# A change to a kernel

A Trainium2 kernel in raw Bass. Each change is traced through the code before it is run; then its result is given, and at the end why.

## The inputs

From the reference program:

~~~python
kernel_name = 'mk_cond_resid_d2_seqx_r2_81a4c7'
~~~

The reference program's inputs, by name, type and shape:

~~~text
x: float32 [64, 128, 512]
itok_B_0_63: int32 [64]
itok_B_0_15: int32 [64]
L0_cond_W: float32 [64, 512, 512]
L0_cond_b: float32 [64, 512]
L1_cond_fc1_w: float32 [2048, 512]
L1_cond_fc1_b: float32 [2048]
L1_cond_fc2_w: float32 [384, 2048]
L1_cond_fc2_b: float32 [384]
L1_cond_experts_w: float32 [16, 128, 2048]
L1_cond_experts_b: float32 [16, 128]
~~~

## The kernel

This version passes the check below. Parts that the changes do not touch are left out, as marked.

~~~python
import concourse.bass as bass
from concourse import mybir
from contextlib import ExitStack
F32 = mybir.dt.float32
F32R = mybir.dt.float32r
I32 = mybir.dt.int32
ALU = mybir.AluOpType
ACT = mybir.ActivationFunctionType
P = 128
DGE_SCRATCH = 1024
def build(nc, x, cat_ids, exp_ids, l0_w, l0_b, fc1_w, fc1_b, fc2_w, fc2_b, exp_w, exp_b, out):
    B, S, D = x.shape
    HID = fc1_w.shape[0]
    SHARED = fc2_w.shape[0]
    PART = exp_w.shape[1]
    assert S == P and PART == P and D == 4 * P and SHARED + PART == D
    GB = 4
    NG = B // GB
    KD = D // P
    NC = HID // P
    assert NC == GB * KD
    NS = SHARED // P
    NQ = HID // D
    QUAD = 4
    WSLOTS = 2
    W0SLOTS = 8
    S0SLOTS = 5
    WHOLE = 0
    SPLIT = GB - WHOLE
    L0_ORDER = tuple(range(NC))
    L0_STEPS = (2, 3, 5, 7, 9, 10, 11, 12)
    PSLOTS = 2
    OWN_PREP = 6
    Q = 32
    NPREP = NC + NS * NQ
    ctx = ExitStack()
    with ctx:
        def sb(name, shape, dt=F32):
            return ctx.enter_context(nc.sbuf_tensor(name, shape, dt))
        def pb(name):
            return ctx.enter_context(nc.psum_tensor(name, [P, 512], F32))
        def sem(name):
            return ctx.enter_context(nc.semaphore(name))
        b1 = sb("b1", [P, NC])
        cats = sb("cats", [1, B], I32)
        row_sign = sb("row_sign", [P, NC])
        w1 = sb("w1", [P, 2, KD, HID], F32R)
        W2_SIZE = 2 * NC * SHARED
        RING_SIZE = 2 * 2 * (GB // 2) * (3 * P)
        w2e = sb("w2e", [P, W2_SIZE + RING_SIZE], F32R)
# ... lines 51 to 57 left out
        x_blocks = sb("x_blocks", [P, D])
        x_whole_t = sb("x_whole_t", [P, D])
        x_t = sb("x_t", [P, 2, KD, S], F32R)
        b0_all = sb("b0_all", [P, D])
        y = sb("y", [P, GB, D])
        y_t = sb("y_t", [P, 2, KD, GB, S], F32R)
        prep_raw = sb("prep_raw", [P, 2, D])
        g_raw = sb("g_raw", [P, 2, GB * S])
        h = sb("h", [P, 2, 2, GB * S], F32R)
        e_blocks = sb("e_blocks", [P, 2, GB, QUAD * P])
        e_whole = sb("e_whole", [P, GB * P])
        b0_rows = y[0:2 * GB, GB - 1, :]
        b0_high = w2e[0:2 * GB, W2_SIZE - 2 * D:W2_SIZE - D]
        b0_halves = w2e[0:2 * GB, W2_SIZE - D:W2_SIZE]
        row_of = w1[0:2 * GB, 1, KD - 1, HID - GB * P:HID]
        y_hold = w_raw[:, WSLOTS:WSLOTS + 2, :]
        y_rows = nc.dram_tensor("y_rows", (GB, P, D), F32, kind="Internal").ap()
        be_all = sb("be_all", [P, GB, PART])
        resid = sb("resid", [P, GB, D])
        exps = sb("exps", [1, B], I32)
        ps_out = [pb(f"ps_out{b}") for b in range(GB)]
        ps_h = pb("ps_h")
        ps_y = pb("ps_y")
        ps_e = pb("ps_e")
        ps_t = pb("ps_t")
        b1_in = sem("b1_in")
        b2_in = sem("b2_in")
        cats_in = sem("cats_in")
        exps_in = sem("exps_in")
        prep_in = [sem(f"prep_in{i}") for i in range(PSLOTS)]
        first_prep_in = [sem(f"first_prep_in{t}") for t in range(OWN_PREP)]
        w0_in = [sem(f"w0_in{j}") for j in range(NC)]
        w_in = [sem(f"w_in{i}") for i in range(WSLOTS)]
        y_stored = sem("y_stored")
        y_blocks_in = sem("y_blocks_in")
        x_blocks_in = sem("x_blocks_in")
        x_in = sem("x_in")
        first_x_in = [sem(f"first_x_in{b}") for b in range(GB)]
        b0_in = sem("b0_in")
        b0_rows_in = sem("b0_rows_in")
        be_in = sem("be_in")
        e_in = [sem(f"e_in{i}") for i in range(2)]
        out_stored = sem("out_stored")
        ident_zeroed = sem("ident_zeroed")
        ident_ready = sem("ident_ready")
        b0_high_ready = sem("b0_high_ready")
        row_of_zeroed = sem("row_of_zeroed")
        row_of_high = sem("row_of_high")
        row_of_ready = sem("row_of_ready")
        row_sign_set = sem("row_sign_set")
        row_sign_ready = sem("row_sign_ready")
        b0_ready = sem("b0_ready")
        xb_ready = sem("xb_ready")
        resid_ready = sem("resid_ready")
        prep_turned = sem("prep_turned")
        x_turned = sem("x_turned")
        y_turned = sem("y_turned")
        e_turned = sem("e_turned")
# ... lines 116 to 119 left out
        w_hi = sem("w_hi")
        x_hi = sem("x_hi")
        y_hi = sem("y_hi")
        e_hi = sem("e_hi")
        gelu_done = sem("gelu_done")
        prep_lo = sem("prep_lo")
        w_lo = sem("w_lo")
        x_lo = sem("x_lo")
# ... lines 128 to 134 left out
        def after(eng, s, value):
            if not (isinstance(value, int) and value <= 0):
                eng.wait_ge(s, value)
        def first(G):
            return isinstance(G, int) and G == 0
        def fc2_tiles(q):
            return [("fc2", NS - 1, q)] + [("fc2", n, q) for n in range(NS - 1)]
        PREP = ([("fc1", m) for m in range(2)] + fc2_tiles(0) + [("fc1", m) for m in range(2, 6)] + fc2_tiles(1)
                + [("fc1", m) for m in range(6, 10)] + fc2_tiles(2) + [("fc1", m) for m in range(10, 14)]
                + fc2_tiles(3) + [("fc1", m) for m in range(14, NC)])
        PREP_FIRST = 7
        PREP_RATE = 2
        assert len(PREP) == NPREP and NPREP - PREP_FIRST <= PREP_RATE * (NC - 1)
        def prep_in_step(g, c, n):
            t = PREP_FIRST + PREP_RATE * (c - 1) + n
            return t if first(g) and c > 0 and t < NPREP else None
        def prep_count(*tile):
            return PREP.index(tile) + 1
        def prep_bank(t):
            return ps_out[t % GB] if t < PREP_FIRST else ps_t
        def prep_tile(t):
            if t < OWN_PREP:
                return (prep_raw[:, 0, :], prep_raw[:, 1, :], be_all[:, :, :].rearrange("p b n -> p (b n)"), b0_all[:, :],
                        g_raw[:, 1, :], x_raw[:, :])[t]
            return prep_raw[:, t % PSLOTS, :]
        def prep_earlier(t):
            return [u for u in range(OWN_PREP, t) if u % PSLOTS == t % PSLOTS]
        def prep_later(u):
            return [t for t in range(OWN_PREP + PSLOTS, NPREP) if max(prep_earlier(t)) == u]
        def prep_dst(t, half):
            if PREP[t][0] == "fc1":
                m = PREP[t][1]
                return w1[:, half, :, m * P:(m + 1) * P]
            _, n, q = PREP[t]
            return w2[:, half, 4 * q:4 * q + 4, n * P:(n + 1) * P]
        def every_fourth(whole, k):
            return whole.rearrange("p (m k) -> p k m", k=KD)[:, k]
        def prep_src(t):
            if PREP[t][0] == "fc1":
                m = PREP[t][1]
                return fc1_w.rearrange("(u p c) d -> u c p d", u=NC // QUAD, c=QUAD)[m // QUAD, m % QUAD]
            _, n, q = PREP[t]
            return fc2_w[n * P:(n + 1) * P, q * QUAD * P:(q + 1) * QUAD * P]
        def experts_of(slot, half):
            return ring[:, slot, half, :, 0:3:2, :]
        def fc2_columns(c, slot, half, b):
            shared = (half * NC + c) * SHARED
            second = W2_SIZE + ((slot * 2 + half) * (GB // 2) + b // 2) * 3 * P + (b % 2) * P
            return bass.AP(w2e, shared, [[W2_SIZE + RING_SIZE, P], [second - shared, 2], [1, 2 * P]])
        def experts_arrived(g, quad):
            return 16 * GB * (P // Q) * (g * (NC // QUAD // 2) + quad // 2 + 1)
        def h_bank(c):
            return ps_h if c % 2 else ps_e
        def l0_count(G, j):
            return L0_ORDER.index(j) + 1 if first(G) else G * NC + j + 1
        def whole(G, b):
            return first(G) and b >= SPLIT
        def x_lows(G, b):
            return min(b + 1, SPLIT) if first(G) else G * GB + b + 1 - WHOLE
        def w_lows(G, j):
            return min(j + 1, SPLIT * KD) if first(G) else G * NC + j + 1 - WHOLE * KD
        def x_whole(G):
            return four(ps_t if first(G) else x_whole_t)
        def x_halves(G, b):
            return h[:, 1, :, :].rearrange("p w (k s) -> p w k s", k=KD) if first(G) and b % 2 else x_t
        def l0_bank(G, b):
            return ps_h if first(G) and b % 2 else ps_y
        def y_bank(b):
            return ps_y if b == GB - 1 else ps_e
        def y_whole(G, b):
            if first(G):
                return four(y_bank(b))
            return four((y_hold[:, 0, :], y_hold[:, 1, :], x_whole_t[:, :], ps_t)[b])
        def w_slot(G, j):
            if first(G) and j % W0SLOTS >= WSLOTS + 2:
                return e_blocks[:, 1, j % W0SLOTS - WSLOTS - 2, :]
            return w_raw[:, j % (W0SLOTS if first(G) else WSLOTS), :]
        def split_slot(G, j):
            if first(G) and j % S0SLOTS >= 2:
                at = W2_SIZE + (j % S0SLOTS - 2) * 2 * D
                return w2e[:, at:at + 2 * D].rearrange("p (w n) -> p w n", w=2)
            return w_split[:, j % (S0SLOTS if first(G) else 2), :, :]
        def slices_in(c):
            return [2 * p + i for p, step in enumerate(L0_STEPS) if step == c for i in range(2)]
        def begun_in(c):
            return [b for b in range(GB) if L0_STEPS[2 * b] == c]
        def summed_in(c):
            return [b for b in range(GB) if L0_STEPS[2 * b + 1] == c]
        def four(bank):
            return bank[:, :].rearrange("p (k n) -> p k n", k=4)
        def groups(eng, body):
            body(0, True)
            with eng.Fori(1, NG - 1) as g:
                body(g, True)
            body(NG - 1, False)
        block = ctx.enter_context(nc.Block())
        def load_prep(eng, t):
            if t < OWN_PREP:
                eng.dma_start(prep_tile(t), prep_src(t)).then_inc(first_prep_in[t], 16)
                return
            eng.wait_ge(prep_turned, t % PSLOTS + 1 if t < OWN_PREP + PSLOTS else max(prep_earlier(t)) + 1)
            eng.dma_start(prep_tile(t), prep_src(t)).then_inc(prep_in[t % PSLOTS], 16)
        @block.sync
        def _(sp):
            def index(table, position, count):
                return sp.value_load(table[0:1, bass.ds(position, 1)], min_val=0, max_val=count - 1)
            def load_x(G, b):
                after(sp, y_ready, G * GB + b)
                sp.dma_start(x_raw[:, :], x[bass.ds(G * GB + b, 1), :, :].rearrange("o s d -> (o s) d"))\
                  .then_inc(x_in, 16)
            def load_first_x(b):
                sp.dma_start(resid[:, b, :], x[b, :, :]).then_inc(first_x_in[b], 16)
            def load_x_blocks(G, b):
                if b == 0:
                    after(sp, y_turned, G * GB)
                elif b == 1:
                    after(sp, x_turned, G * GB + 1)
                else:
                    after(sp, y_turned, G * GB + b - 1)
                for i in range(P // Q):
                    src = x[bass.ds(G * GB + b, 1), :, :].rearrange("o (j q) (i n) -> i q (o j) n", q=Q, n=P)[i]
                    sp.dma_start(x_blocks[i * Q:(i + 1) * Q, :].rearrange("q (j n) -> q j n", n=P), src)\
                      .then_inc(x_blocks_in, 16)
            def load_first_w(j):
                after(sp, w_lo, w_lows(0, j - W0SLOTS))
                src = l0_w[bass.ds(first_cats[j // KD], 1), :, :].rearrange("o (p k) n -> k (o p) n", k=KD)[j % KD]
                sp.dma_start(w_slot(0, j), src).then_inc(w0_in[j], 16)
            def load_w(G, j, cat):
                if j < WSLOTS and first(G - 1):
                    sp.wait_ge(l0_done, NC)
                else:
                    after(sp, w_lo, w_lows(G, j - WSLOTS))
                src = l0_w[bass.ds(cat, 1), :, :].rearrange("o (p k) n -> k (o p) n", k=KD)[j % KD]
                sp.dma_start(w_slot(G, j), src).then_inc(w_in[j % WSLOTS], 16)
            def load_b0(G, b, cat):
                after(sp, xb_ready, (G - 1) * GB + b)
                if first(G - 1) and b == 0:
                    sp.wait_ge(prep_turned, OWN_PREP)
                sp.dma_start(b0_all[:, :], l0_b[bass.ds(cat, 1), :].to_broadcast([P, D])).then_inc(b0_in, 16)
            def category(G, b):
                return index(cats, G * GB + b, l0_w.shape[0])
            def load_l0_in(G, c):
# ... lines 277 to 286 left out
                for b, step in ((0, 0), (1, L0_STEPS[0]), (2, L0_STEPS[1] + 3), (3, L0_STEPS[3] + 3)):
                    if c == step:
                        load_x_blocks(G, b)
            def load_experts(g, quad, idx, batches, blocks=range(P // Q)):
                after(sp, e_turned, g * NC + QUAD * (quad - 1))
                if first(g) and quad == 1:
                    sp.wait_ge(l0_done, NC)
                for b in batches:
                    for i in blocks:
                        src = exp_w[bass.ds(idx[b], 1), :, :]\
                            .rearrange("o (j q) (u i n) -> u i q (o j) n", q=Q, i=P // Q, n=P)[quad, i]
                        sp.dma_start(e_blocks[i * Q:(i + 1) * Q, quad % 2, b, :].rearrange("q (j n) -> q j n", n=P), src)\
                          .then_inc(e_in[quad % 2], 16)
            def load_expert_bias(g, idx):
                after(sp, resid_ready, g * GB)
                if first(g):
                    sp.wait_ge(prep_turned, OWN_PREP)
                for b in range(GB):
                    sp.dma_start(be_all[:, b, :], exp_b[bass.ds(idx[b], 1), :].to_broadcast([P, PART]))\
                      .then_inc(be_in, 16)
            def store(g):
                for b in range(GB):
                    after(sp, out_ready, g * GB + b + 1)
                    sp.dma_start(out[bass.ds(g * GB + b, 1), :, :].rearrange("o s d -> (o s) d"), resid[:, b, :])\
                      .then_inc(out_stored, 16)
            def load_b0_row(b):
                sp.dma_start(b0_rows[b:2 * GB:GB, :], l0_b[bass.ds(first_cats[b], 1), :].to_broadcast([2, D]))\
                  .then_inc(b0_rows_in, 16)
            sp.dma_start(cats[:, :], cat_ids.rearrange("(o n) -> o n", o=1)).then_inc(cats_in, 16)
            sp.dma_start(exps[:, :], exp_ids.rearrange("(o n) -> o n", o=1)).then_inc(exps_in, 16)
            sp.wait_ge(cats_in, 16)
            first_cats = [category(0, 0)]
            load_first_w(0)
            load_first_w(1)
            for b in range(GB):
                if b > 0:
                    first_cats.append(category(0, b))
                load_b0_row(b)
            for j in range(2, 6):
                load_first_w(j)
            load_first_x(2)
            for j in range(6, 9):
                load_first_w(j)
            load_prep(sp, 0)
            load_first_w(9)
            load_first_w(10)
            load_first_x(3)
            sp.wait_ge(exps_in, 16)
            first_experts = [index(exps, b, exp_w.shape[0]) for b in range(GB)]
            for j in range(11, NC):
                load_first_w(j)
                if j < NC - 1:
                    load_experts(0, 0, first_experts, [0], [j - 11])
            for t in range(1, QUAD):
                load_prep(sp, t)
                load_experts(0, 0, first_experts, [t])
            for t in range(QUAD, OWN_PREP + PSLOTS):
                load_prep(sp, t)
            def body(g, more):
                for c in range(NC):
                    if more:
                        load_l0_in(g + 1, c)
                    if c == 0:
                        idx = first_experts if first(g) else [index(exps, g * GB + b, exp_w.shape[0]) for b in range(GB)]
                    b, quad = (c + 1) % GB, (c + 1) // QUAD + 1
                    if quad < NC // QUAD:
                        load_experts(g, quad, idx, [0, 1] if c == 0 else [b])
                    elif more and quad == NC // QUAD:
                        if b == 0:
                            next_idx = [index(exps, (g + 1) * GB + i, exp_w.shape[0]) for i in range(GB)]
                            load_expert_bias(g + 1, next_idx)
                        load_experts(g + 1, 0, next_idx, [b])
                    if c == 0 and not first(g):
                        store(g - 1)
                    if first(g) and c == 1:
                        sp.dma_start(b2_all[:, :], fc2_b.rearrange("(o n) -> o n", o=1).to_broadcast([P, SHARED]))\
                          .then_inc(b2_in, 16)
                        load_expert_bias(0, first_experts)
                if not more:
                    store(g)
            groups(sp, body)
            sp.wait_ge(out_stored, 16 * B)
        @block.gpsimd
        def _(pool):
            nc.gpsimd.memset(ident[:, :], 0.0).then_inc(ident_zeroed, 1)
            pool.wait_ge(ident_zeroed, 1)
            nc.gpsimd.affine_select(out=ident[:, :], in_=ident[:, :], compare_op=ALU.not_equal, fill=1.0,
                                    base=0, pattern=[[-1, P]], channel_multiplier=1).then_inc(ident_ready, 1)
            nc.gpsimd.memset(row_of.bitcast(F32), 0.0).then_inc(row_of_zeroed, 1)
            nc.gpsimd.memset(row_sign[0:2 * GB, 0:1], -1.0).then_inc(row_sign_set, 1)
            pool.wait_ge(row_of_zeroed, 1)
            for n, done in enumerate((row_of_high, row_of_ready)):
                if n == 1:
                    pool.wait_ge(row_of_high, 1)
                nc.gpsimd.affine_select(out=row_of.rearrange("p (b m) -> p b m", b=GB),
                                        in_=row_of.bitcast(F32).rearrange("p (b m) -> p b m", b=GB),
                                        compare_op=ALU.not_equal, fill=1.0, base=-n * GB,
                                        pattern=[[-1, GB], [0, P]], channel_multiplier=1).then_inc(done, 1)
            pool.wait_ge(row_sign_set, 1)
            nc.gpsimd.memset(row_sign[0:GB, 0:1], 0.0).then_inc(row_sign_ready, 1)
            pool.wait_ge(row_sign_ready, 1)
            pool.wait_ge(b0_rows_in, 16 * GB)
            nc.gpsimd.tensor_scalar(b0_high, b0_rows, row_sign[0:2 * GB, 0:1], None, ALU.mult).then_inc(b0_high_ready, 1)
            pool.wait_ge(b0_high_ready, 1)
            nc.gpsimd.tensor_tensor(b0_halves, b0_high.bitcast(F32), b0_rows, ALU.add).then_inc(b0_ready, 1)
        @block.scalar
        def _(act):
            def w_high(G, j):
                if first(G):
                    act.wait_ge(w0_in[j], 16)
                else:
                    after(act, w_in[j % WSLOTS], 16 * ((G - 1) * (NC // WSLOTS) + j // WSLOTS + 1))
                if not first(G):
                    after(act, l0_done, l0_count(G, j - 2))
                elif j >= S0SLOTS:
                    act.wait_ge(l0_done, l0_count(0, j - S0SLOTS))
                nc.scalar.copy(split_slot(G, j)[:, 0, :], w_slot(G, j)).then_inc(w_hi, 1)
            def x_high(G, b):
                after(act, x_turned, G * GB + b + 1)
                after(act, l0_done, G * NC + (b - 1 if first(G) else b) * KD)
                dst = four(x_whole_t) if whole(G, b) else x_halves(G, b)[:, 0, :, :]
                nc.scalar.copy(dst, x_whole(G)).then_inc(x_hi, 1)
            def y_high(G, b):
                after(act, y_turned, G * GB + b + 1)
                after(act, fc1_done, G * NC)
                nc.scalar.copy(y_t[:, 0, :, b, :], y_whole(G, b)).then_inc(y_hi, 1)
            def store_y(G, b):
                after(act, y_ready, G * GB + b + 1)
                act.dma_start(y_rows[b, :, :], y[:, b, :]).then_inc(y_stored, 16)
            def load_y_blocks(G, b):
                after(act, y_stored, 16 * ((G - 1) * GB + b + 1))
                if b + 1 < GB:
                    after(act, x_turned, G * GB + b + 2)
                else:
                    after(act, y_turned, G * GB + b)
                for i in range(P // Q):
                    src = y_rows[b, :, :].rearrange("(j q) (i n) -> i q j n", q=Q, n=P)[i]
                    act.dma_start(x_blocks[i * Q:(i + 1) * Q, :].rearrange("q (j n) -> q j n", n=P), src)\
                       .then_inc(y_blocks_in, 16)
            def e_high(g, c):
                after(act, e_turned, g * NC + c + 1)
                after(act, fc2_done, (g * NC + c - 1) * GB)
                nc.scalar.copy(experts_of(c % 2, 0), e_whole[:, :].rearrange("p (q v n) -> p q v n", q=GB // 2, v=2))\
                    .then_inc(e_hi, 1)
            def prep_high(t):
                if t is None:
                    return
                act.wait_ge(prep_turned, t + 1)
                nc.scalar.copy(prep_dst(t, 0), four(prep_bank(t))).then_inc(prep_hi, 1)
                for u in prep_later(t):
                    load_prep(act, u)
            def gelu(g, c):
                after(act, fc1_done, g * NC + c + 1)
                after(act, h_lo, g * NC + c - 1)
                nc.scalar.activation(g_raw[:, c % 2, :], h_bank(c)[:, :], ACT.Gelu, bias=b1[:, c:c + 1])\
                    .then_inc(gelu_done, 1)
            for b in range(2):
                act.dma_start(resid[:, b, :], x[b, :, :]).then_inc(first_x_in[b], 16)
            act.dma_start(b1[:, :].rearrange("p (u c) -> p u c", c=QUAD), fc1_b.rearrange("(u p c) -> p u c", p=P, c=QUAD))\
               .then_inc(b1_in, 16)
            act.wait_ge(ident_ready, 1)
            nc.scalar.activation(g_raw[:, 0, 0:1], ident[:, 0:1], ACT.Gelu)
            x_high(0, 0)
# ... lines 450 to 469 left out
            w_high(0, 15)
            prep_high(1)
            y_high(0, 3)
            prep_high(2)
            prep_high(3)
            prep_high(4)
            prep_high(5)
            act.wait_ge(b1_in, 16)
            def body(g, more):
                for c in range(NC):
                    if more:
                        for j in slices_in(c):
                            w_high(g + 1, j)
                        for b in begun_in(c):
                            x_high(g + 1, b)
                    e_high(g, c)
                    if more:
                        for b in summed_in(c - 1):
                            store_y(g + 1, b)
                        for b in summed_in(c - 2):
                            load_y_blocks(g + 1, b)
                    gelu(g, c)
                    if first(g) and c == 0:
                        prep_high(6)
                    for n in range(PREP_RATE):
                        prep_high(prep_in_step(g, c, n))
                if more:
                    for b in range(GB):
                        y_high(g + 1, b)
            groups(act, body)
        @block.vector
        def _(dve):
            def split_of(whole_t):
                return whole_t.rearrange("p (k j q) -> p k j q", k=KD, q=Q)
            def blocks_of(blocks):
                return blocks.rearrange("p (j r k) -> p k j r", k=KD, r=Q)
            def minus(dst, whole, high):
                return nc.vector.tensor_tensor(dst, whole, high.bitcast(F32), ALU.subtract)
            def prep_low(t):
                if t is None:
                    return
                dve.wait_ge(prep_hi, t + 1)
                minus(prep_dst(t, 1), four(prep_bank(t)), prep_dst(t, 0)).then_inc(prep_lo, 1)
            def w_low(G, j):
                after(dve, w_hi, w_lows(G, j))
                minus(split_slot(G, j)[:, 1, :], w_slot(G, j), split_slot(G, j)[:, 0, :]).then_inc(w_lo, 1)
            def turn_x(G, b):
                after(dve, x_blocks_in, 16 * (P // Q) * ((G - 1) * GB + b + 1))
                after(dve, x_lo, x_lows(G, b) - 1)
                nc.vector.transpose(split_of(x_whole_t[:, :]), blocks_of(x_blocks[:, :])).then_inc(x_turned, 1)
            def x_low(G, b):
                after(dve, x_hi, G * GB + b + 1)
                minus(x_halves(G, b)[:, 1, :, :], x_whole(G), x_halves(G, b)[:, 0, :, :]).then_inc(x_lo, 1)
            def y_low(G, b):
                after(dve, y_hi, G * GB + b + 1)
                minus(y_t[:, 1, :, b, :], y_whole(G, b), y_t[:, 0, :, b, :]).then_inc(y_lo, 1)
            def turn_y(G, b):
                after(dve, y_blocks_in, 16 * (P // Q) * ((G - 1) * GB + b + 1))
                dst = (y_hold[:, 0, :], y_hold[:, 1, :], x_whole_t[:, :], ps_t[:, :])[b]
                nc.vector.transpose(split_of(dst), blocks_of(x_blocks[:, :])).then_inc(y_turned, 1)
            def y_sum(G, b):
                after(dve, l0_done, l0_count(G, b * KD + KD - 1))
                if not first(G):
                    after(dve, xb_ready, (G - 1) * GB + b + 1)
                after(dve, resid_ready, (G - 1) * GB + b + 1)
                nc.vector.tensor_tensor(y[:, b, :], l0_bank(G, b)[:, :], resid[:, b, :] if first(G) else x_raw[:, :], ALU.add)\
                    .then_inc(y_ready, 1)
            def add_b0(G, b):
                after(dve, x_in, 16 * ((G - 1) * GB + b + 1))
                after(dve, b0_in, 16 * ((G - 1) * GB + b + 1))
                nc.vector.tensor_tensor(x_raw[:, :], x_raw[:, :], b0_all[:, :], ALU.add).then_inc(xb_ready, 1)
            def add_out_bias(G, b):
                after(dve, y_ready, G * GB + b + 1)
                after(dve, out_stored, G * GB * 16)
                if first(G) and b == 0:
                    dve.wait_ge(x_turned, GB)
                    dve.wait_ge(b2_in, 16)
                if b == 0:
                    after(dve, be_in, (G + 1) * GB * 16)
                nc.vector.tensor_tensor(resid[:, b, 0:SHARED], y[:, b, 0:SHARED], b2_all[:, :], ALU.add)
                nc.vector.tensor_tensor(resid[:, b, SHARED:D], y[:, b, SHARED:D], be_all[:, b, :], ALU.add)\
                    .then_inc(resid_ready, 1)
            def turn_e(g, c):
                if c % QUAD == 0:
                    quad = c // QUAD
                    after(dve, e_in[quad % 2], experts_arrived(g, quad))
                after(dve, e_lo, g * NC + c)
                src = e_blocks[:, (c // QUAD) % 2, :, :].rearrange("p b (j r c) -> p c (b j) r", c=QUAD, r=Q)[:, c % QUAD]
                nc.vector.transpose(e_whole[:, :].rearrange("p (a q) -> p a q", q=Q), src).then_inc(e_turned, 1)
            def e_low(g, c):
                after(dve, e_hi, g * NC + c + 1)
                minus(experts_of(c % 2, 1), e_whole[:, :].rearrange("p (q v n) -> p q v n", q=GB // 2, v=2),
                      experts_of(c % 2, 0)).then_inc(e_lo, 1)
            def copy_last(g, c):
                after(dve, fc2_done, (g * NC + c - 1) * GB)
                if first(g) and c % 4 == 0:
                    dve.wait_ge(prep_lo, prep_count("fc2", NS - 1, c // 4))
                nc.vector.tensor_copy(ring[:, c % 2, :, :, 1, :],
                                      w2[:, :, c, SHARED - P:].unsqueeze(2).to_broadcast([P, 2, GB // 2, P]))\
                    .then_inc(last_ready, 1)
            def h_high(g, c):
                after(dve, gelu_done, g * NC + c + 1)
                after(dve, fc2_done, (g * NC + c - 1) * GB)
                nc.vector.tensor_copy(h[:, c % 2, 0, :], g_raw[:, c % 2, :]).then_inc(h_hi, 1)
            def h_low(g, c):
                after(dve, h_hi, g * NC + c + 1)
                minus(h[:, c % 2, 1, :], g_raw[:, c % 2, :], h[:, c % 2, 0, :]).then_inc(h_lo, 1)
            def result(g, b):
                after(dve, fc2_done, (g * NC + NC - 1) * GB + b + 1)
                after(dve, resid_ready, g * GB + b + 1)
                moves = [(0, 0, D)] if b % 2 else [(0, 0, 2 * P), (2 * P, 3 * P, P), (3 * P, 2 * P, P)]
                for at, bank_at, n in moves:
                    last = nc.vector.tensor_tensor(resid[:, b, at:at + n], ps_out[b][:, bank_at:bank_at + n],
                                                   resid[:, b, at:at + n], ALU.add)
                last.then_inc(out_ready, 1)
            x_low(0, 0)
            w_low(0, 0)
            w_low(0, 1)
            x_low(0, 1)
            for j in range(2, 5):
                w_low(0, j)
            y_sum(0, 0)
# ... lines 592 to 609 left out
            w_low(0, 15)
            prep_low(1)
            y_sum(0, 3)
            y_low(0, 3)
            prep_low(2)
            prep_low(3)
            turn_e(0, 0)
            prep_low(4)
            prep_low(5)
            def body(g, more):
                for c in range(NC):
                    if more:
                        for j in slices_in(c):
                            w_low(g + 1, j)
                        for b in begun_in(c):
                            x_low(g + 1, b)
                    copy_last(g, c)
                    if c == 0 and not first(g):
                        for b in range(GB):
                            result(g - 1, b)
                    e_low(g, c)
                    h_high(g, c)
                    if first(g) and c == 0:
                        prep_low(6)
                    prep_low(prep_in_step(g, c, 0))
                    h_low(g, c)
                    if c + 1 < NC:
                        turn_e(g, c + 1)
                    prep_low(prep_in_step(g, c, 1))
                    for b in range(GB):
                        if c == 2 * b + 2:
                            add_out_bias(g, b)
                    if more:
                        if c == L0_STEPS[0] - 1:
                            turn_x(g + 1, 0)
                        for b in summed_in(c - 2):
                            turn_y(g + 1, b)
                        for b in summed_in(c):
                            if b + 1 < GB:
                                turn_x(g + 1, b + 1)
                            add_b0(g + 1, b)
                            y_sum(g + 1, b)
                if more:
                    for b in range(GB):
                        y_low(g + 1, b)
                    turn_e(g + 1, 0)
            groups(dve, body)
            for b in range(GB):
                result(NG - 1, b)
        @block.tensor
        def _(pe):
            def turn(bank, tiles):
                for n, tile in enumerate(tiles):
                    last = nc.tensor.transpose(bank[:, n * P:(n + 1) * P], tile, ident[:, :])
                return last
            def turn_x(b):
                pe.wait_ge(first_x_in[b], 16)
                if b > 0:
                    pe.wait_ge(x_lo, x_lows(0, b - 1))
                turn(ps_t, [every_fourth(resid[:, b, :], k) for k in range(KD)]).then_inc(x_turned, 1)
            def turn_y(b):
                pe.wait_ge(y_ready, b + 1)
                after(pe, y_lo, b)
                turn(y_bank(b), [every_fourth(y[:, b, :], k) for k in range(KD)])\
                    .then_inc(y_turned, 1)
            def turn_prep(t):
                if t is None:
                    return
                if t < OWN_PREP:
                    pe.wait_ge(first_prep_in[t], 16)
                else:
                    pe.wait_ge(prep_in[t % PSLOTS], 16 * (len(prep_earlier(t)) + 1))
                if t < PREP_FIRST:
                    after(pe, prep_lo, t - 3)
                else:
                    pe.wait_ge(prep_lo, t)
                turn(prep_bank(t), [every_fourth(prep_tile(t), k) for k in range(KD)]).then_inc(prep_turned, 1)
            def l0_slice(G, j):
                b, k = j // KD, j % KD
                if k == 0:
                    if whole(G, b):
                        pe.wait_ge(x_hi, b + 1)
                    else:
                        after(pe, x_lo, x_lows(G, b))
                    after(pe, y_ready, G * GB + (b - 1 if first(G) else b))
                if whole(G, b):
                    pe.wait_ge(w0_in[j], 16)
                else:
                    after(pe, w_lo, w_lows(G, j))
                if first(G) and k == KD - 1:
                    pe.wait_ge(b0_ready, 1)
                    pe.wait_ge(row_of_ready, 1)
                    nc.tensor.matmul(l0_bank(G, b)[:, :], row_of[:, b * P:(b + 1) * P], b0_halves, start=False, stop=False)
                if whole(G, b):
                    last = nc.tensor.matmul(l0_bank(G, b)[:, :], four(x_whole_t)[:, k, :], w_slot(G, j),
                                            start=k == 0, stop=k == KD - 1)
                else:
                    for n, (a, w) in enumerate(((0, 0), (0, 1), (1, 0))):
                        last = nc.tensor.matmul(l0_bank(G, b)[:, :], x_halves(G, b)[:, a, k, :], split_slot(G, j)[:, w, :],
                                                start=(k == 0 and n == 0), stop=(k == KD - 1 and n == 2))
                last.then_inc(l0_done, 1)
            def fc1_part(c, at, end, tiles):
                for k in tiles:
                    for n, (a, w) in enumerate(((0, 0), (1, 0), (0, 1))):
                        last = nc.tensor.matmul(h_bank(c)[:, at * S:end * S], w1[:, w, k, c * P:(c + 1) * P],
                                                y_t[:, a, k, at:end, :].rearrange("p b s -> p (b s)"),
                                                start=(k == 0 and n == 0), stop=(k == KD - 1 and n == 2))
                return last
            def fc1_ahead(c, tiles):
                pe.wait_ge(y_lo, GB - 1)
                if c == 1:
                    pe.wait_ge(y_ready, GB)
                pe.wait_ge(prep_lo, prep_count("fc1", c))
                fc1_part(c, 0, GB - 1, tiles)
            def fc1(g, c):
                if c == 0:
                    after(pe, y_lo, (g + 1) * GB)
                if first(g):
                    pe.wait_ge(prep_lo, prep_count("fc1", c))
                after(pe, gelu_done, g * NC + c - 1)
                fc1_part(c, GB - 1 if first(g) and c < 2 else 0, GB, range(KD)).then_inc(fc1_done, 1)
            def fc2(g, c):
                after(pe, h_lo, g * NC + c + 1)
                after(pe, e_lo, g * NC + c + 1)
                after(pe, last_ready, g * NC + c + 1)
                if first(g) and c % 4 == 0:
                    pe.wait_ge(prep_lo, prep_count("fc2", NS - 2, c // 4))
                for b in range(GB):
                    if c == 0:
                        after(pe, out_ready, (g - 1) * GB + b + 1)
                    for n, (a, w) in enumerate(((0, 0), (0, 1), (1, 0))):
                        last = nc.tensor.matmul(ps_out[b][:, :], h[:, c % 2, a, b * S:(b + 1) * S],
                                                fc2_columns(c, c % 2, w, b),
                                                start=(c == 0 and n == 0), stop=(c == NC - 1 and n == 2))
                    last.then_inc(fc2_done, 1)
            def keep_busy(n):
                for _ in range(n):
                    nc.tensor.matmul(ps_h[:, 0:P], ident[:, :], ident[:, :], start=True, stop=True)
            pe.wait_ge(ident_ready, 1)
            keep_busy(12)
            turn_x(0)
            keep_busy(6)
            turn_x(1)
            keep_busy(8)
            for j in range(5):
                l0_slice(0, j)
            turn_y(0)
            l0_slice(0, 5)
            l0_slice(0, 6)
            turn_x(2)
# ... lines 760 to 780 left out
            def body(g, more):
                for c in range(NC):
                    fc1(g, c)
                    if first(g) and c == 0:
                        turn_prep(5)
                        turn_prep(6)
                    turn_prep(prep_in_step(g, c, 0))
                    if c >= 1:
                        fc2(g, c - 1)
                    turn_prep(prep_in_step(g, c, 1))
                    if more:
                        for j in slices_in(c):
                            l0_slice(g + 1, j)
                fc2(g, NC - 1)
            groups(pe, body)
_INS = ["x", "itok_B_0_63", "itok_B_0_15", "L0_cond_W", "L0_cond_b", "L1_cond_fc1_w", "L1_cond_fc1_b",
        "L1_cond_fc2_w", "L1_cond_fc2_b", "L1_cond_experts_w", "L1_cond_experts_b"]
def kernel(**inputs):
# ... lines 799 to 803 left out
    for name in _INS:
        a = np.ascontiguousarray(inputs[name])
        arrays[f"in_{name}"] = a
        args.append(nc.dram_tensor(f"in_{name}", a.shape, mybir.dt.from_np(a.dtype), kind="ExternalInput").ap())
    result = nc.dram_tensor("out_0", arrays["in_x"].shape, F32, kind="ExternalOutput").ap()
# ... lines 809 to 812 left out
~~~

## The check

Each version is built for the chip and then run in the instruction-level simulator with its race detector on. The run must end, and the outputs must be finite and agree with the reference within bounds. A version can fail by a data race, a semaphore race, a deadlock, NaN or inf, wrong values, a read of memory that it has not written, or a refusal by the build. The simulator fills memory that was never written with NaN and refuses most reads of bytes that still belong to an earlier tile.

## Change 1, to the kernel above

~~~diff
--- before.py
+++ after.py
@@ -66,10 +66,15 @@
         h = sb("h", [P, 2, 2, GB * S], F32R)
         e_blocks = sb("e_blocks", [P, 2, GB, QUAD * P])
         e_whole = sb("e_whole", [P, GB * P])
-        b0_rows = y[0:2 * GB, GB - 1, :]
-        b0_high = w2e[0:2 * GB, W2_SIZE - 2 * D:W2_SIZE - D]
-        b0_halves = w2e[0:2 * GB, W2_SIZE - D:W2_SIZE]
-        row_of = w1[0:2 * GB, 1, KD - 1, HID - GB * P:HID]
+        NCAT = l0_w.shape[0]
+        assert 2 * NCAT == P
+        b0_table = y[:, GB - 1, :]
+        b0_high = w2e[:, W2_SIZE - 2 * D:W2_SIZE - D]
+        b0_halves = w2e[:, W2_SIZE - D:W2_SIZE]
+        row_of = w1[:, 1, KD - 1, HID - GB * P:HID]
+        half_sign = row_sign[:, 0:1]
+        category_no = row_sign[:, 4:5].bitcast(I32)
+        first_cats_all = row_sign[:, 8:8 + GB].bitcast(I32)
         y_hold = w_raw[:, WSLOTS:WSLOTS + 2, :]
         y_rows = nc.dram_tensor("y_rows", (GB, P, D), F32, kind="Internal").ap()
         be_all = sb("be_all", [P, GB, PART])
@@ -94,18 +99,17 @@
         x_in = sem("x_in")
         first_x_in = [sem(f"first_x_in{b}") for b in range(GB)]
         b0_in = sem("b0_in")
-        b0_rows_in = sem("b0_rows_in")
+        b0_table_in = sem("b0_table_in")
+        first_cats_in = sem("first_cats_in")
         be_in = sem("be_in")
         e_in = [sem(f"e_in{i}") for i in range(2)]
         out_stored = sem("out_stored")
         ident_zeroed = sem("ident_zeroed")
         ident_ready = sem("ident_ready")
         b0_high_ready = sem("b0_high_ready")
-        row_of_zeroed = sem("row_of_zeroed")
-        row_of_high = sem("row_of_high")
         row_of_ready = sem("row_of_ready")
-        row_sign_set = sem("row_sign_set")
-        row_sign_ready = sem("row_sign_ready")
+        category_no_ready = sem("category_no_ready")
+        half_sign_ready = sem("half_sign_ready")
         b0_ready = sem("b0_ready")
         xb_ready = sem("xb_ready")
         resid_ready = sem("resid_ready")
@@ -144,14 +148,16 @@
                 + fc2_tiles(3) + [("fc1", m) for m in range(14, NC)])
         PREP_FIRST = 7
         PREP_RATE = 2
-        assert len(PREP) == NPREP and NPREP - PREP_FIRST <= PREP_RATE * (NC - 1)
+        assert len(PREP) == NPREP and NPREP - PREP_FIRST <= PREP_RATE * (NC - 2)
         def prep_in_step(g, c, n):
-            t = PREP_FIRST + PREP_RATE * (c - 1) + n
-            return t if first(g) and c > 0 and t < NPREP else None
+            t = PREP_FIRST + PREP_RATE * (c - 2) + n
+            return t if first(g) and c > 1 and t < NPREP else None
         def prep_count(*tile):
             return PREP.index(tile) + 1
         def prep_bank(t):
-            return ps_out[t % GB] if t < PREP_FIRST else ps_t
+            return ps_out[t % GB] if t < 5 else ps_y if t == 6 else ps_t
+        def x_bank(b):
+            return ps_out[GB - 1] if b % 2 else ps_t
         def prep_tile(t):
             if t < OWN_PREP:
                 return (prep_raw[:, 0, :], prep_raw[:, 1, :], be_all[:, :, :].rearrange("p b n -> p (b n)"), b0_all[:, :],
@@ -193,8 +199,8 @@
             return min(b + 1, SPLIT) if first(G) else G * GB + b + 1 - WHOLE
         def w_lows(G, j):
             return min(j + 1, SPLIT * KD) if first(G) else G * NC + j + 1 - WHOLE * KD
-        def x_whole(G):
-            return four(ps_t if first(G) else x_whole_t)
+        def x_whole(G, b):
+            return four(x_bank(b) if first(G) else x_whole_t)
         def x_halves(G, b):
             return h[:, 1, :, :].rearrange("p w (k s) -> p w k s", k=KD) if first(G) and b % 2 else x_t
         def l0_bank(G, b):
@@ -309,38 +315,33 @@
                     after(sp, out_ready, g * GB + b + 1)
                     sp.dma_start(out[bass.ds(g * GB + b, 1), :, :].rearrange("o s d -> (o s) d"), resid[:, b, :])\
                       .then_inc(out_stored, 16)
-            def load_b0_row(b):
-                sp.dma_start(b0_rows[b:2 * GB:GB, :], l0_b[bass.ds(first_cats[b], 1), :].to_broadcast([2, D]))\
-                  .then_inc(b0_rows_in, 16)
             sp.dma_start(cats[:, :], cat_ids.rearrange("(o n) -> o n", o=1)).then_inc(cats_in, 16)
+            sp.dma_start(first_cats_all, cat_ids[0:GB].rearrange("(o n) -> o n", o=1).to_broadcast([P, GB]))\
+              .then_inc(first_cats_in, 16)
+            for at in (0, NCAT):
+                sp.dma_start(b0_table[at:at + NCAT, :], l0_b[:, :]).then_inc(b0_table_in, 16)
             sp.dma_start(exps[:, :], exp_ids.rearrange("(o n) -> o n", o=1)).then_inc(exps_in, 16)
             sp.wait_ge(cats_in, 16)
-            first_cats = [category(0, 0)]
-            load_first_w(0)
-            load_first_w(1)
+            first_cats = []
+            for j in range(NC):
+                if j % KD == 0:
+                    first_cats.append(category(0, j // KD))
+                load_first_w(j)
+                if j == 7:
+                    load_first_x(2)
+                if j == 9:
+                    load_prep(sp, 0)
+                if j == 11:
+                    load_first_x(3)
+            load_prep(sp, 1)
+            sp.wait_ge(exps_in, 16)
+            first_experts = []
             for b in range(GB):
+                first_experts.append(index(exps, b, exp_w.shape[0]))
+                load_experts(0, 0, first_experts, [b])
                 if b > 0:
-                    first_cats.append(category(0, b))
-                load_b0_row(b)
-            for j in range(2, 6):
-                load_first_w(j)
-            load_first_x(2)
-            for j in range(6, 9):
-                load_first_w(j)
-            load_prep(sp, 0)
-            load_first_w(9)
-            load_first_w(10)
-            load_first_x(3)
-            sp.wait_ge(exps_in, 16)
-            first_experts = [index(exps, b, exp_w.shape[0]) for b in range(GB)]
-            for j in range(11, NC):
-                load_first_w(j)
-                if j < NC - 1:
-                    load_experts(0, 0, first_experts, [0], [j - 11])
-            for t in range(1, QUAD):
-                load_prep(sp, t)
-                load_experts(0, 0, first_experts, [t])
-            for t in range(QUAD, OWN_PREP + PSLOTS):
+                    load_prep(sp, b + 1)
+            for t in range(QUAD + 1, OWN_PREP + PSLOTS):
                 load_prep(sp, t)
             def body(g, more):
                 for c in range(NC):
@@ -372,23 +373,16 @@
             pool.wait_ge(ident_zeroed, 1)
             nc.gpsimd.affine_select(out=ident[:, :], in_=ident[:, :], compare_op=ALU.not_equal, fill=1.0,
                                     base=0, pattern=[[-1, P]], channel_multiplier=1).then_inc(ident_ready, 1)
-            nc.gpsimd.memset(row_of.bitcast(F32), 0.0).then_inc(row_of_zeroed, 1)
-            nc.gpsimd.memset(row_sign[0:2 * GB, 0:1], -1.0).then_inc(row_sign_set, 1)
-            pool.wait_ge(row_of_zeroed, 1)
-            for n, done in enumerate((row_of_high, row_of_ready)):
-                if n == 1:
-                    pool.wait_ge(row_of_high, 1)
-                nc.gpsimd.affine_select(out=row_of.rearrange("p (b m) -> p b m", b=GB),
-                                        in_=row_of.bitcast(F32).rearrange("p (b m) -> p b m", b=GB),
-                                        compare_op=ALU.not_equal, fill=1.0, base=-n * GB,
-                                        pattern=[[-1, GB], [0, P]], channel_multiplier=1).then_inc(done, 1)
-            pool.wait_ge(row_sign_set, 1)
-            nc.gpsimd.memset(row_sign[0:GB, 0:1], 0.0).then_inc(row_sign_ready, 1)
-            pool.wait_ge(row_sign_ready, 1)
-            pool.wait_ge(b0_rows_in, 16 * GB)
-            nc.gpsimd.tensor_scalar(b0_high, b0_rows, row_sign[0:2 * GB, 0:1], None, ALU.mult).then_inc(b0_high_ready, 1)
+            nc.gpsimd.iota(category_no[0:NCAT, :], pattern=[[0, 1]], base=0, channel_multiplier=1)
+            nc.gpsimd.iota(category_no[NCAT:P, :], pattern=[[0, 1]], base=0, channel_multiplier=1)\
+                .then_inc(category_no_ready, 1)
+            nc.gpsimd.memset(half_sign[0:NCAT, :], 0.0)
+            nc.gpsimd.memset(half_sign[NCAT:P, :], -1.0).then_inc(half_sign_ready, 1)
+            pool.wait_ge(half_sign_ready, 1)
+            pool.wait_ge(b0_table_in, 32)
+            nc.gpsimd.tensor_scalar(b0_high, b0_table, half_sign, None, ALU.mult).then_inc(b0_high_ready, 1)
             pool.wait_ge(b0_high_ready, 1)
-            nc.gpsimd.tensor_tensor(b0_halves, b0_high.bitcast(F32), b0_rows, ALU.add).then_inc(b0_ready, 1)
+            nc.gpsimd.tensor_tensor(b0_halves, b0_high.bitcast(F32), b0_table, ALU.add).then_inc(b0_ready, 1)
         @block.scalar
         def _(act):
             def w_high(G, j):
@@ -405,7 +399,7 @@
                 after(act, x_turned, G * GB + b + 1)
                 after(act, l0_done, G * NC + (b - 1 if first(G) else b) * KD)
                 dst = four(x_whole_t) if whole(G, b) else x_halves(G, b)[:, 0, :, :]
-                nc.scalar.copy(dst, x_whole(G)).then_inc(x_hi, 1)
+                nc.scalar.copy(dst, x_whole(G, b)).then_inc(x_hi, 1)
             def y_high(G, b):
                 after(act, y_turned, G * GB + b + 1)
                 after(act, fc1_done, G * NC)
@@ -473,7 +467,6 @@
             prep_high(2)
             prep_high(3)
             prep_high(4)
-            prep_high(5)
             act.wait_ge(b1_in, 16)
             def body(g, more):
                 for c in range(NC):
@@ -490,6 +483,7 @@
                             load_y_blocks(g + 1, b)
                     gelu(g, c)
                     if first(g) and c == 0:
+                        prep_high(5)
                         prep_high(6)
                     for n in range(PREP_RATE):
                         prep_high(prep_in_step(g, c, n))
@@ -519,7 +513,7 @@
                 nc.vector.transpose(split_of(x_whole_t[:, :]), blocks_of(x_blocks[:, :])).then_inc(x_turned, 1)
             def x_low(G, b):
                 after(dve, x_hi, G * GB + b + 1)
-                minus(x_halves(G, b)[:, 1, :, :], x_whole(G), x_halves(G, b)[:, 0, :, :]).then_inc(x_lo, 1)
+                minus(x_halves(G, b)[:, 1, :, :], x_whole(G, b), x_halves(G, b)[:, 0, :, :]).then_inc(x_lo, 1)
             def y_low(G, b):
                 after(dve, y_hi, G * GB + b + 1)
                 minus(y_t[:, 1, :, b, :], y_whole(G, b), y_t[:, 0, :, b, :]).then_inc(y_lo, 1)
@@ -582,6 +576,11 @@
                     last = nc.vector.tensor_tensor(resid[:, b, at:at + n], ps_out[b][:, bank_at:bank_at + n],
                                                    resid[:, b, at:at + n], ALU.add)
                 last.then_inc(out_ready, 1)
+            dve.wait_ge(category_no_ready, 1)
+            dve.wait_ge(first_cats_in, 16)
+            nc.vector.tensor_tensor(row_of.rearrange("p (b m) -> p b m", b=GB),
+                                    first_cats_all.unsqueeze(2).to_broadcast([P, GB, P]),
+                                    category_no.unsqueeze(2).to_broadcast([P, GB, P]), ALU.is_equal).then_inc(row_of_ready, 1)
             x_low(0, 0)
             w_low(0, 0)
             w_low(0, 1)
@@ -615,7 +614,6 @@
             prep_low(3)
             turn_e(0, 0)
             prep_low(4)
-            prep_low(5)
             def body(g, more):
                 for c in range(NC):
                     if more:
@@ -629,10 +627,11 @@
                             result(g - 1, b)
                     e_low(g, c)
                     h_high(g, c)
-                    if first(g) and c == 0:
-                        prep_low(6)
                     prep_low(prep_in_step(g, c, 0))
                     h_low(g, c)
+                    if first(g) and c == 0:
+                        prep_low(5)
+                        prep_low(6)
                     if c + 1 < NC:
                         turn_e(g, c + 1)
                     prep_low(prep_in_step(g, c, 1))
@@ -664,9 +663,9 @@
                 return last
             def turn_x(b):
                 pe.wait_ge(first_x_in[b], 16)
-                if b > 0:
+                if b > 1:
                     pe.wait_ge(x_lo, x_lows(0, b - 1))
-                turn(ps_t, [every_fourth(resid[:, b, :], k) for k in range(KD)]).then_inc(x_turned, 1)
+                turn(x_bank(b), [every_fourth(resid[:, b, :], k) for k in range(KD)]).then_inc(x_turned, 1)
             def turn_y(b):
                 pe.wait_ge(y_ready, b + 1)
                 after(pe, y_lo, b)
@@ -679,9 +678,11 @@
                     pe.wait_ge(first_prep_in[t], 16)
                 else:
                     pe.wait_ge(prep_in[t % PSLOTS], 16 * (len(prep_earlier(t)) + 1))
-                if t < PREP_FIRST:
-                    after(pe, prep_lo, t - 3)
-                else:
+                if t == GB - 1:
+                    pe.wait_ge(x_lo, GB)
+                elif t == GB:
+                    pe.wait_ge(prep_lo, 1)
+                elif t >= PREP_FIRST:
                     pe.wait_ge(prep_lo, t)
                 turn(prep_bank(t), [every_fourth(prep_tile(t), k) for k in range(KD)]).then_inc(prep_turned, 1)
             def l0_slice(G, j):
@@ -746,11 +747,11 @@
                 for _ in range(n):
                     nc.tensor.matmul(ps_h[:, 0:P], ident[:, :], ident[:, :], start=True, stop=True)
             pe.wait_ge(ident_ready, 1)
-            keep_busy(12)
+            keep_busy(6)
             turn_x(0)
-            keep_busy(6)
+            keep_busy(1)
             turn_x(1)
-            keep_busy(8)
+            keep_busy(4)
             for j in range(5):
                 l0_slice(0, j)
             turn_y(0)
~~~

### Trace

**1. The hunks.**
- Views: `b0_table`, `b0_high`, `b0_halves` and `row_of` grow from 8 to 128 partitions. `half_sign`, `category_no` and `first_cats_all` are columns 0, 4 and 8–11 of `row_sign`.
- Semaphores: new are `b0_table_in`, `first_cats_in`, `category_no_ready`, `half_sign_ready`; five old ones go.
- `prep_in_step` starts at c=2. `prep_bank`: t0–4 `ps_out`, t5 `ps_t`, t6 `ps_y`. `x_bank`: odd b in `ps_out[3]`.
- `x_whole` takes b.
- SP: bias table and category broadcast loaded; first loads reordered.
- Pool: two iotas, two memsets, bias split over 128 rows.
- ScalarE: `prep_high(5)` moves behind `gelu(0,0)`.
- VectorE: `is_equal` builds `row_of`; `prep_low(5)`, `prep_low(6)` move behind `h_low(0,0)`.
- - PE: changed waits in `turn_x` and `turn_prep`; fewer `keep_busy`.

Parts of the three prologues, `load_l0_in` and `kernel` are left out.

**2. Sizes.** NC=16, D=512, HID=2048, SHARED=384, NS=3, NQ=4, NPREP=28. The input `itok_B_0_63` points to NCAT=64, so `2 * NCAT == P` holds. The assert reads 21 ≤ 28. No tensor is added.

**3. Bias value.** Rows 0–63 have sign 0: `b0_high`=0 and `b0_halves` is the rounded bias. Rows 64–127 have sign −1: `b0_halves` is bias minus its rounded value. With `category_no[p]` = p mod 64, `row_of[p,b,:]` is 1 at p=cat and p=cat+64, and the K=128 matmul adds high plus low. Is the second iota counted from its own first partition? The Trainium skill does not say. Were it absolute, rows 64–127 would never match and only the rounding remainder of the bias would be lost.

**4. First reads of new names.**
- `b0_table`: two DMAs give 32, and Pool waits `b0_table_in, 32`, the full count.
- `first_cats_all`: an I32 view filled from `cat_ids`, the source that also fills the I32 `cats`, so no cast arises on SP. VectorE waits 16.
- `row_of`: all 128×512 written by `is_equal`; PE waits `row_of_ready`.
- The three `row_sign` views lie at bytes 0, 16 and 32–47, disjoint.
- `category_no` and `half_sign`: each has two writers on disjoint partitions, with the increment on the second only. The Trainium skill, GPSIMD Engine Reference, warns that consecutive Pool instructions are no barrier between cores. It also states that each core starts the next instruction after finishing its share of the previous one, and that completion needs all eight cores. The second increment therefore follows every core's share of the first. Both readers wait on that increment.
- - Of the removed waits, `row_of_zeroed`, `row_of_high` and `row_sign_set` guarded removed instructions; `row_sign_ready` and `b0_rows_in` guarded the bias `tensor_scalar`, which now waits `half_sign_ready` and `b0_table_in`.

**5. Legality.** `is_equal` has two SBUF inputs starting at partition 0, with small int32 values exact in fp32, and an F32R output of 0 or 1. Pool touches only SBUF, at partitions 0 and 64.

**6. Wider aliases.** `y[:,3,:]` is next written by `y_sum(0,3)` after `l0_done` 16; slice 15 waited `b0_ready`. `row_of` lies in `w1` for m=12–15 (t21, 22, 26, 27). The bias halves lie in the last 1024 columns of `w2` (q=3, t23–25). Those writes wait on `prep_hi`, then `prep_turned`, incremented by PE transposes issued after every first-group `l0_slice` matmul. The Trainium skill, TensorE page, states that matmuls complete in program order, which orders these overwrites.

**7. Banks.**
- `turn_x(1)` writes fresh `ps_out[3]` while readers work on `ps_t`: different banks, so the dropped wait is not needed.
- `turn_x(2)` into `ps_t` waits `x_lo` 2; `turn_x(3)` into `ps_out[3]` waits 3. Each `x_low` waited `x_hi`, so the ScalarE read is covered.
- t3 into `ps_out[3]` waits `x_lo, GB`; t4 into `ps_out[0]` waits `prep_lo, 1`.
- t5 into `ps_t` has no wait of its own. The last readers are those of x(2), and `x_lo` 4 was already awaited for t3.
- t6 into `ps_y`: this is `y_bank(3)`, and `fc1(0,0)` just before waits `y_lo` 4.
- Can `l0_slice(1,0)` at c=2 overwrite `ps_y` under t6's readers? `turn_prep(7)` precedes it in that step with `pe.wait_ge(prep_lo, t)` = 7, which covers t5 and t6.
- `fc2(0,0)` writes all `ps_out` after `prep_count("fc2",1,0)`=5, exactly t0–4.
- `turn_y(1,3)` writes `ps_t` at c=14. t27 is read at c=12 before `y_sum(1,3)` in VectorE's FIFO queue, and that sum feeds `y_blocks_in` through `store_y`.

**8. Later prep against its consumers.** PREP: t0,1 fc1 0,1; t2–4 q0; t5–8 fc1 2–5; t9–11 q1; t12–15 fc1 6–9; t16–18 q2; t19–22 fc1 10–13; t23–25 q3; t26,27 fc1 14,15. Step c turns 7+2(c−2) and the next one.
- `fc1(4)` needs t7 (c=2); `fc1(6)` t12 (c=4); `fc1(10)` t19 (c=8); `fc1(14)` t26 (c=11); `fc1(15)` t27 (c=12).
- `copy_last(4)` needs t9 (c=3); 8 needs t16 (c=6); 12 needs t23 (c=10).
- `fc2(4)`, issued at step 5, needs t11 (c=4); `fc2(8)` t18 (c=7); `fc2(12)` t25 (c=11).

Every producer sits in an earlier step; the smallest margin is one step.

**9. Cycles at c=0–2.** PE runs `fc1(0,0)`, then t5 (needs `first_prep_in[5]`) and t6 (needs `prep_in[0]` 16, loaded after `prep_turned` 1). ScalarE runs `gelu(0,0)`, then highs 5 and 6, then loads t8. VectorE runs `h_low(0,0)`, then lows 5 and 6. `fc1(0,1)` needs `prep_lo` 2, `fc2(0,0)` needs 5, `fc1(0,2)` needs 6. At c=2, t7 needs `prep_lo` 7 from c=0. t8 needs `prep_lo` 8 and `prep_in[0]` 32; `prep_low(7)` follows `h_high(0,2)`, which needs only `gelu_done` 3 and `fc2_done` 4. Counts rise in t order on all three engines, and no wait points back.

**10. SP order.** `load_first_w(8)` waits `w_lo` 1, j=11 waits 4, j=15 waits 8. x(2) is issued before the first such wait. Prep 0 follows j=9 and x(3) follows j=11; `w_low(0,0..3)` are printed near the top of VectorE's stream, behind its waits on `category_no_ready` and `first_cats_in`, and need w0–3 and x(0), x(1). Prep 1 follows j=15 as it did. Preps issued: 0, 1, then 2–4 in the b loop, then 5–7. Experts: 4×4×16=256, equal to `experts_arrived(0,0)`. They land in `e_blocks[:,0]`, while `w_slot` borrows slot 1. `idx[b]` is appended before use.

**11. Weighing.** No fault certain on every schedule was found. The riskiest new access is the unwaited transpose of t6 into `ps_y` and its reuse by `l0_slice(1,0)`, closed by `after(pe, y_lo, (g + 1) * GB)` and `pe.wait_ge(prep_lo, t)`. Lesser risks are the Pool pairs with one increment and the build's view of int32 inputs with an F32R output. The version is expected to pass.

Verdict before the run: it passes the check (chance of passing: 77 in 100).

### Result

The version failed with a data race.

~~~text
RaceCondition: Serialization hazard (Pool instruction with Q7 core 4 writing SBUF partitions 64-79 then Pool instruction with Q7 core 0 writing SBUF partitions 64-79): the earlier instruction is Pool instruction #7 and engine Pool is only synchronized with Pool instructions through #5 when the current instruction issues; two Q7 cores both reading, or both writing, the same 16 SBUF partitions at the same time can corrupt data and hang the Pool engine (seen on trn2 hardware). Make the Pool engine wait for the earlier instruction's completion before it issues the current one.
Earlier instruction:
I-2050 :  PL TensorScalarAffineSelect out=[dt.float32@ident_set:[[128, 128], [1, 128]]] in=[R[Pool_val_1065353216_2051], dt.float32@ident_set:[[128, 128], [1, 128]]] base=0 pattern=[[-1, 128]] channel_multiplier=1 compare_op=AluOpType.not_equal fill_value=nan  update:S[ident_ready]++1
Current instruction:
I-2054 :  PL Iota out=[dt.int32@row_sign_set+1028:[[16, 64], [1, 1]]] pattern=[[0, 1]] base=0 channel_multiplier=1  update:S[category_no_ready]++1
~~~

## Trying a fix

The earlier instruction is Pool #7, the `affine_select` on all 128 rows of `ident`; there core 4 serves partitions 64-79. The current one is the iota on `category_no[NCAT:P, :]`. Pool cores are counted from the operand's start partition, so core 0 writes 64-79 there. Different tensors do not matter: two cores may write the same 16 partitions at once. Pool has waited only on `ident_zeroed`, hence "through #5". Change 1 replaced instructions starting at partition 0 with two that start at 64. Step 4 compared only the like-shaped halves. A repair must have Pool await `ident_ready` before that iota. This also covers the second `half_sign` memset. The two iotas and two memsets conflict nowhere, and `half_sign_ready` already guards the return to 128 rows at `tensor_scalar`.

~~~diff
--- before.py
+++ after.py
@@ -375,4 +375,5 @@
                                     base=0, pattern=[[-1, P]], channel_multiplier=1).then_inc(ident_ready, 1)
             nc.gpsimd.iota(category_no[0:NCAT, :], pattern=[[0, 1]], base=0, channel_multiplier=1)
+            pool.wait_ge(ident_ready, 1)
             nc.gpsimd.iota(category_no[NCAT:P, :], pattern=[[0, 1]], base=0, channel_multiplier=1)\
                 .then_inc(category_no_ready, 1)
~~~

The wait holds back the second iota until every core has finished the `affine_select`, and the `half_sign` memsets follow it. `ident_ready` is raised earlier in the same Pool stream and only counts up, so no cycle arises and no other waiter changes. What could still show is a fault the first one hid: the second iota counting from partition 0, or one increment standing for two writers. Both seem less likely than a pass. Chance of passing: 80 in 100.

The patched version passed the check.

The run confirms that awaiting `ident_ready` before the second iota cures the hazard in the simulator; the patched version was not run on a chip. The wait is a real ordering. It is not the only repair, as the "must" above has it: a wait on the completion of a later Pool instruction, such as an increment put on the first iota, would order the `affine_select` too, in the way that `half_sign_ready` covers the second iota. The wait chosen gives up only the overlap of `affine_select` with that iota and the Pool work behind it; the first iota stays free. A pass within bounds does not prove by itself where the second iota counts from, since step 3 puts only a rounding remainder at stake.

## Why change 1 failed

Two Q7 cores must not both write, nor both read, the same 16 partitions at once, even in different tensors; the rule comes from the message. Before the change Pool did not await `ident_ready` either, but its printed compute operands all started at partition 0, so each partition stayed with one core.

Consecutive Pool instructions are no barrier between the cores, as step 4 cited, so nothing held the iota back. On trn2, the clash has been seen to corrupt data and hang the engine, as the message says; whether the cores meet depends on timing.

The trace in hindsight. Step 5 noted "Pool touches only SBUF, at partitions 0 and 64" and closed it as a question of legality. Step 4 compared Pool instructions only within one name: "each has two writers on disjoint partitions". No step paired the new iotas with the preceding `affine_select`, although step 4 cited the warning that Pool instructions are no barrier. The unchecked assumptions were that different tensors cannot conflict and that a start at partition 64 keeps the native core mapping.

The printed code showed `ident_ready` incremented but never awaited by Pool, followed by the first Pool operand starting away from partition 0. That novelty deserved more doubt. Step 11 ranked the risks wrongly: it named the reuse of `ps_y` as the riskiest access, left this pair out of its lesser risks, and expected a pass.

The bank orders of step 7 and the margins of step 8 hold. The single-increment pairs named as a lesser risk in step 11 stay in the patched version, which settles only the simulator's view of them.

To carry over. When a change adds or moves a GpSimd compute instruction, or drops a Pool wait, compare the start and the partitions of each operand with those of every earlier Pool compute instruction not yet known to be complete, whatever tensors they touch. Where both write, or both read, the same partitions from different starts, so that different cores serve them, Pool must first wait for the earlier instruction to complete, for example on its own semaphore or on that of a later Pool compute instruction, or by an explicit drain. This holds as well for a return from partition 64 to a start at 0.
